# A change to a kernel

A Trainium2 kernel in raw Bass. Each change is traced through the code before it is run; then its result is given, and at the end why.

## The inputs

The reference program's inputs, by name, type and shape:

~~~text
L0_attn_x: float32 [4, 1024, 256]
L0_attn_w_qkv: float32 [768, 256]
L0_attn_w_out: float32 [256, 256]
L0_ffn_wqkv: float32 [2, 256, 1536]
L0_ffn_q_scale: float32 [2, 64]
L0_ffn_k_scale: float32 [2, 64]
L0_ffn_wo: float32 [2, 512, 256]
L0_ffn_ln_g: float32 [2, 256]
L0_ffn_ln_b: float32 [2, 256]
L0_ffn_w1: float32 [2, 256, 1364]
L0_ffn_b1: float32 [2, 1364]
L0_ffn_w2: float32 [2, 682, 256]
L0_ffn_b2: float32 [2, 256]
~~~

## The kernel

This version passes the check below. Parts that the changes do not touch are left out, as marked.

~~~python
from contextlib import ExitStack
import numpy as np
import concourse.bass as bass
from concourse import mybir
F32 = mybir.dt.float32
F32R = mybir.dt.float32r
ALU = mybir.AluOpType
ACT = mybir.ActivationFunctionType
AX_X = mybir.AxisListType.X
P = 128
B, L, D = 4, 1024, 256
KD = D // P
TILES = L // P
G_HEADS, G_DIM = 16, 16
UNITS = B * G_HEADS // 2
SPLIT = 4 * G_DIM
CH = 512
EPS = 1e-5
STORES = 4 * KD + KD
def flat(ap):
# ... lines 21 to 27 stand in the diff
        sem = lambda n: ctx.enter_context(nc.semaphore(n))
        ident = sb("a_ident", [P, P])
        wqkv = sb("a_wqkv", [P, KD, 3 * D])
        table = sb("a_rope", [P, TILES, 2, G_DIM])
        x_in = sb("x_in", [P, 2, 4, D])
        stats = sb("stats", [P, 2, 4, 6])
        moments = sb("moments", [P, 2, 4, 2])
        half = sb("half", [P, 4])
        rstd = sb("rstd", [P, 2, 4])
        xn = sb("xn", [P, 2, 4, D])
        xs = sb("xs", [P, 2, KD, CH])
        roped = sb("roped", [P, 2, 2 * D])
        turned = sb("turned", [P, 2, 2 * D])
        qkr = sb("qkr", [P, 2, 2 * D])
        split = sb("split", [P, 2, 4, 2, CH], F32R)
        v_sb = sb("v_sb", [P, 2, 4, D])
        ps_x = [ps(f"ps_x{k}", [P, CH]) for k in range(KD)]
        ps_qk = [ps(f"ps_qk{k}", [P, CH]) for k in range(2)]
        ps_v = [ps(f"ps_v{k}", [P, CH]) for k in range(2)]
        ps_t = [ps(f"ps_t{k}", [P, CH]) for k in range(2)]
        dve_passed, pool_passed = sem("a_dve_passed"), sem("a_pool_passed")
        consts_in = sem("consts_in")
        x_loaded = [sem(f"x_loaded{c}") for c in range(2)]
        half_set = sem("half_set")
        stats_done = sem("stats_done")
        moments_done = sem("moments_done")
        eps_added = sem("eps_added")
        rstd_done = sem("rstd_done")
        xn_done = sem("xn_done")
        x_turned = sem("x_turned")
        xs_done = sem("xs_done")
        xnt_done = sem("xnt_done")
        qk_mm = sem("qk_mm")
        v_mm = sem("v_mm")
        v_copied = sem("v_copied")
        rope_cos = sem("rope_cos")
        rope_sin = sem("rope_sin")
        rope_sum = sem("rope_sum")
# ... lines 66 to 72 stand in the diff
                def load(i, c):
                    src = x[bass.ds(i, 1), c * CH:(c + 1) * CH, :].rearrange("o (t p) n -> p (o t) n", p=P)
                    sp.dma_start(x_in[:, c, :, :], src).then_inc(x_loaded[c], 16)
                def store(i, c):
                    sp.wait_ge(low_done, 8 * i + 4 * c + 4)
                    for part, dram in ((0, qs_dram), (1, ks_dram)):
                        for f in range(KD):
                            for s in range(2):
                                dst = dram[bass.ds(2 * i + f, 1), :, s, :, c * CH:(c + 1) * CH].rearrange("o h d n -> (o h) d n")
                                sp.dma_start(dst, split[:, c, 2 * part + f, s, :].bitcast(F32)).then_inc(stored[c], 16)
                    sp.wait_ge(v_copied, 8 * i + 4 * c + 4)
                    for f in range(KD):
                        dst = v_dram[bass.ds(2 * i + f, 1), c * 4:c * 4 + 4, :, :].rearrange("o t p n -> p (o t) n")
                        sp.dma_start(dst, v_sb[:, c, :, f * P:(f + 1) * P]).then_inc(stored[c], 16)
                load(0, 0)
                sp.dma_start(ident[:, :], ident_in).then_inc(consts_in, 16)
                sp.dma_start(wqkv[:, :, :], wqkv_t.rearrange("(k p) n -> p k n", p=P)).then_inc(consts_in, 16)
                sp.dma_start(table[:, :, :, :], rope.rearrange("(t p) s n -> p t s n", p=P)).then_inc(consts_in, 16)
                load(0, 1)
                def load_next(i):
                    for c in range(2):
                        sp.wait_ge(xn_done, 8 * i + 4 * c + 4)
                        load(i + 1, c)
                load_next(0)
                with sp.Fori(0, B - 2) as i:
                    store(i, 0)
                    load_next(i + 1)
                    store(i, 1)
# ... lines 101 to 108 stand in the diff
                nc.gpsimd.memset(xnt[:, :, :, 0:1], 0.0).then_inc(half_set, 1)
                pool.wait_ge(half_set, 2)
                def inverse_deviation(i, c):
                    pool.wait_ge(moments_done, 8 * i + 4 * c + 4)
                    apart(pool, pool_passed)
                    nc.gpsimd.tensor_scalar(rstd[:, c, :], moments[:, c, :, 1], EPS, None, ALU.add).then_inc(eps_added, 1)
                    pool.wait_ge(eps_added, 2 * i + c + 1)
                    nc.gpsimd.tensor_tensor(rstd[:, c, :], rstd[:, c, :], half[:, :], ALU.pow).then_inc(rstd_done, 1)
                def body(i, last):
                    for c in range(2):
                        pool.wait_ge(xs_done, 4 * i + 2 * c + 2)
                        apart(pool, pool_passed)
                        for k in range(KD):
                            nc.gpsimd.tensor_copy(xnt[:, k, bass.ds(2 * i + c, 1), 1:].rearrange("p o n -> p (o n)"),
                                                  xs[:, c, k, :]).then_inc(xnt_done, 1)
                        if c == 0:
                            nc.gpsimd.tensor_copy(xnt[:, :, bass.ds(2 * i + 1, 1), 0:1].rearrange("p k o n -> p k (o n)"),
                                                  xs[:, 0, :, CH - 1:]).then_inc(xnt_done, 1)
                        for t in range(4 * c, 4 * c + 4):
                            pool.wait_ge(rope_sin, 8 * i + t + 1)
                            if t >= 2:
                                pool.wait_ge(qk_turned, 8 * i + t - 1)
                            elif not isinstance(i, int) or i:
                                pool.wait_ge(qk_turned, 8 * i + t - 1)
                            nc.gpsimd.tensor_tensor(qkr[:, t % 2, :], roped[:, t % 2, :], turned[:, t % 2, :],
                                                    ALU.add).then_inc(rope_sum, 1)
                            if not last and t in (1, 4):
                                inverse_deviation(i + 1, t // 4)
                inverse_deviation(0, 0)
                inverse_deviation(0, 1)
                if wt:
                    pool.wait_ge(rstd_done, 2)
                    wt.clear(nc)
                body(0, False)
                with pool.Fori(1, B - 1) as i:
                    body(i, False)
                body(B - 1, True)
            @block.vector
            def _(dve):
                def normalise(i, c):
                    dve.wait_ge(x_loaded[c], 16 * i + 16)
                    for t in range(4):
# ... lines 151 to 162 left out
                def rotate(i, t, first):
# ... lines 164 to 166 left out
                    src = ps_qk[t % 2][:, :].rearrange("p (h n) -> p h n", n=G_DIM)
                    cos = table[:, t, 0, :].rearrange("p (o n) -> p o n", o=1).broadcast_to([P, 2 * G_HEADS, G_DIM])
                    sin = table[:, t, 1, :].rearrange("p (o n) -> p o n", o=1)
                    a = roped[:, t % 2, :].rearrange("p (h n) -> p h n", n=G_DIM)
                    r = turned[:, t % 2, :].rearrange("p (h n) -> p h n", n=G_DIM)
                    hd = G_DIM // 2
# ... lines 173 to 200 left out
                with dve.Fori(1, B - 1) as i:
                    body(i, False, False)
                body(B - 1, False, True)
            @block.scalar
            def _(act):
# ... lines 206 to 212 left out
                def body(i, first, last):
                    if first:
                        take_x(i, 0, True)
                    for t in range(TILES):
                        c = t // 4
                        if t % 4 == 0 and not first:
                            act.wait_ge(stored[c], 16 * STORES * i)
# ... lines 220 to 229 left out
                with act.Fori(1, B - 1) as i:
                    body(i, False, False)
                body(B - 1, False, True)
            @block.tensor
            def _(pe):
                def turn_x(i, c, first):
                    pe.wait_ge(xn_done, 8 * i + 4 * c + 4)
                    if c or not first:
                        pe.wait_ge(xs_done, 4 * i + 2 * c)
                    for k in range(KD):
                        for t in range(4):
                            mm = nc.tensor.transpose(ps_x[k][:, t * P:(t + 1) * P], xn[:, c, t, k * P:(k + 1) * P], ident[:, :])
                        mm.then_inc(x_turned, 1)
                def project(i, t, first):
                    c, s = t // 4, slice((t % 4) * P, (t % 4 + 1) * P)
                    if t % 4 == 0:
                        pe.wait_ge(xs_done, 4 * i + 2 * c + 2)
                    if t >= 2 or not first:
                        pe.wait_ge(rope_sin, 8 * i + t - 1)
                        pe.wait_ge(v_copied, 8 * i + t - 1)
                    for k in range(KD):
                        mm = nc.tensor.matmul(ps_qk[t % 2][:, :], xs[:, c, k, s], wqkv[:, k, 0:2 * D], start=(k == 0), stop=(k == KD - 1))
                    mm.then_inc(qk_mm, 1)
                    for k in range(KD):
                        mm = nc.tensor.matmul(ps_v[t % 2][:, 0:D], xs[:, c, k, s], wqkv[:, k, 2 * D:], start=(k == 0), stop=(k == KD - 1))
                    mm.then_inc(v_mm, 1)
                def turn_qk(i, t, first):
                    pe.wait_ge(rope_sum, 8 * i + t + 1)
                    if t >= 2 or not first:
                        pe.wait_ge(low_done, 8 * i + t - 1)
                    for f in range(4):
                        mm = nc.tensor.transpose(ps_t[t % 2][:, f * P:(f + 1) * P], qkr[:, t % 2, f * P:(f + 1) * P], ident[:, :])
                    mm.then_inc(qk_turned, 1)
                def body(i, first, last):
                    if first:
                        turn_x(i, 0, True)
                    for t in range(TILES):
                        project(i, t, first)
                        if t == 2:
                            turn_x(i, 1, first)
                        if t == TILES - 1 and not last:
                            turn_x(i + 1, 0, False)
                        if t:
                            turn_qk(i, t - 1, first)
                        elif not first:
                            turn_qk(i - 1, TILES - 1, False)
                    if last:
                        turn_qk(i, TILES - 1, False)
                pe.wait_ge(consts_in, 48)
                body(0, True, False)
# ... lines 280 to 286 stand in the diff
        sem = lambda n: ctx.enter_context(nc.semaphore(n))
        NB = 4
# ... lines 289 to 299 stand in the diff
        max_hl = sb("max_hl", [P, 2, 2, TILES], F32R)
        max_rows = sb("max_rows", [4 * TILES, P])
        o_sb = sb("o_sb", [P, 2, CH])
        ps_st = [ps(f"ps_st{j}", [P, L]) for j in range(2)]
        ps_m = [ps(f"ps_m{k}", [P, CH]) for k in range(3)]
        ps_o = ps("ps_o", [P, CH])
        pool_passed = sem("g_pool_passed")
        ident_loaded = sem("g_ident_loaded")
        v_ones = sem("v_ones")
        k_ones = sem("k_ones")
        qk_in = [sem(f"qk_in{u}") for u in range(NB)]
        v_loaded = sem("v_loaded")
        v_placed = sem("v_placed")
        rows_zeroed = sem("rows_zeroed")
        m_ready = sem("m_ready")
        m_used = sem("m_used")
        max_found = sem("max_found")
        max_high = sem("max_high")
        split_done = sem("split_done")
        turned = sem("turned_maxima")
        rows_out = sem("rows_out")
        rows_in = [sem(f"rows_in{u}") for u in range(NB)]
        st_ready = sem("st_ready")
        exp_done = sem("exp_done")
        pv_done = sem("pv_done")
        o_copied = sem("o_copied")
        o_stored = [sem(f"o_stored{c}") for c in range(2)]
        HALF = 2 * TILES
        USES = 2 * HALF
        LEAD = USES + HALF
        M_BANKS = 3
        TURN = 6
        ITERS = UNITS // NB
        def place(base, k):
            return (base + HALF + k) % USES if isinstance(base, int) else k
        def bank(base, k):
            return ps_m[place(base, k) % M_BANKS]
        def before(base, k):
            return USES % M_BANKS if place(base, k) < USES % M_BANKS else M_BANKS
        with nc.Block() as block:
            @block.sync
            def _(sp):
                def load(i, u):
                    for j in range(2):
                        head = 2 * u + j
                        src = qs_dram[bass.ds(i, 1), head, :, :, :].rearrange("o s d n -> (o s d) n")
                        sp.dma_start(q_st[u][j][0:SPLIT, :].bitcast(F32),
                                     src.unsqueeze(0).broadcast_to([2, 2 * G_DIM, L])).then_inc(qk_in[u], 16)
                        for s in range(2):
                            src = ks_dram[bass.ds(i, 1), head, s, :, :].rearrange("o d n -> (o d) n")
                            sp.dma_start(k_st[u][j][2 * s * G_DIM:2 * (s + 1) * G_DIM, :].bitcast(F32),
                                         src.unsqueeze(0).broadcast_to([2, G_DIM, L])).then_inc(qk_in[u], 16)
                def load_v(i):
                    sp.dma_start(v_in[:, :, :], v_dram[bass.ds(i, 1), :, :, :].rearrange("o t p n -> p (o t) n")).then_inc(v_loaded, 16)
                def place_rows(i, u):
                    sp.wait_ge(rows_out, NB * i + u + 1)
                    for j in range(2):
                        sp.dma_start(q_st[u][j][SPLIT:ROWS, :].bitcast(F32),
                                     max_rows[j * 2 * TILES:(j + 1) * 2 * TILES, :]).then_inc(rows_in[u], 16)
                def store_o(i, u):
                    sp.wait_ge(o_copied, NB * i + u + 1)
                    dst = o_dram[bass.ds(NB * i + u, 1), :, :].rearrange("o p n -> (o p) n")
                    sp.dma_start(dst, o_sb[:, u % 2, :]).then_inc(o_stored[u % 2], 16)
                def body(i, first, last):
                    for u in range(NB):
                        if u:
                            store_o(i, u - 1)
                        elif not first:
                            store_o(i - 1, NB - 1)
                        if u < NB - 1:
                            place_rows(i, u + 1)
                        elif not last:
                            place_rows(i + 1, 0)
                        if not last:
                            if u == 0:
                                sp.wait_ge(v_placed, TILES * (i + 1))
                                load_v(i + 1)
                            sp.wait_ge(st_ready, 2 * TILES * (NB * i + u) + 2 * TILES)
# ... lines 378 to 387 stand in the diff
                wt.load_small(nc, sp)
                wt.load_wo(sp, 0)
                wt.load_w2(sp, 0)
                sp.wait_ge(wt.raw, 32)
                wt.load_wqkv(sp, 0)
                wt.load_w1(sp, 0)
                body(0, True, False)
                with sp.Fori(1, ITERS - 1) as i:
                    body(i, False, False)
                body(ITERS - 1, False, True)
                for c in range(2):
                    sp.wait_ge(o_stored[c], UNITS // 2 * 16)
            @block.gpsimd
            def _(pool):
                def zero_rows(u, end):
                    for j in range(2):
                        nc.gpsimd.memset(q_st[u][j][SPLIT:end, :].bitcast(F32), 0.0).then_inc(rows_zeroed, 1)
                for u in range(NB):
                    zero_rows(u, PADDED)
                pool.wait_ge(rows_zeroed, 2 * NB)
                for cols in (slice(0, 1), slice(1 + G_DIM, 2 * G_DIM)):
                    nc.gpsimd.memset(v_st[:, :, :, cols], 1.0).then_inc(v_ones, 1)
                def place_v(i, kt):
                    pool.wait_ge(v_loaded, 16 * i + 16)
                    apart(pool, pool_passed)
                    nc.gpsimd.tensor_copy(v_st[:, kt, :, 1:1 + G_DIM], v_in[:, kt, :].rearrange("p (e n) -> p e n", n=G_DIM)).then_inc(v_placed, 1)
                def split_maxima(n):
                    pool.wait_ge(max_found, n + 1)
                    if not isinstance(n, int) or n:
                        pool.wait_ge(turned, n)
                    nc.gpsimd.tensor_tensor(max_hl[:, :, 0, :], row_max[:, :, :], zeros[:, :, :], ALU.add).then_inc(max_high, 1)
                    pool.wait_ge(max_high, n + 1)
                    nc.gpsimd.tensor_tensor(max_hl[:, :, 1, :], row_max[:, :, :], max_hl[:, :, 0, :], ALU.subtract).then_inc(split_done, 1)
                def body(i, last):
                    for u in range(NB):
                        n = NB * i + u
                        if not last or u + 1 < NB:
                            pool.wait_ge(rows_zeroed, 2 * UNITS if last else 2 * (NB + n))
                            pool.wait_ge(v_placed, TILES * (i + 1))
                            split_maxima(n + 1)
                        if not last:
                            if u == NB - 1:
                                for kt in range(TILES - 1):
                                    pool.wait_ge(pv_done, TILES * n + kt + 1)
                                    place_v(i + 1, kt)
                            pool.wait_ge(st_ready, 2 * TILES * n + 2 * TILES)
                            pool.wait_ge(split_done, n + 2)
                            if u == NB - 1:
                                pool.wait_ge(v_placed, TILES * (i + 2) - 1)
                            apart(pool, pool_passed)
                            zero_rows(u, ROWS)
                            if isinstance(i, int):
                                pool.wait_ge(rows_zeroed, 2 * (NB + n + 1))
                                wt.split_part(nc, pool, u)
                            if u == NB - 1:
                                pool.wait_ge(pv_done, TILES * n + TILES)
                                pool.wait_ge(rows_zeroed, 2 * (NB + n + 1))
                                place_v(i + 1, TILES - 1)
                nc.gpsimd.memset(zeros[:, :, :], 0.0).then_inc(v_ones, 1)
                pool.wait_ge(v_ones, 3)
                for kt in range(TILES):
                    place_v(0, kt)
                split_maxima(0)
# ... lines 451 to 455 left out
            def _(pe):
                def maxima_scores(base, use, u, qt, j, h):
                    if not isinstance(base, int) or base + use >= M_BANKS:
                        pe.wait_ge(m_used, base + use + 1 - before(base, use))
                    nc.tensor.matmul(bank(base, use)[:, :], q_st[u][j][:, qt * P:(qt + 1) * P],
                                     k_st[u][j][:, h * CH:(h + 1) * CH], start=True, stop=True).then_inc(m_ready, 1)
# ... lines 462 to 471 left out
                def turn_maxima(n, kt):
# ... lines 473 to 475 left out
                    nc.tensor.transpose(ps_st[0][0:4 * TILES, 0:P], max_hl[:, :, :, :].rearrange("p a b c -> p (a b c)").bitcast(F32),
                                        ident[:, :]).then_inc(turned, 1)
                def scores(n, kt, u, j, more):
# ... lines 479 to 483 left out
                    for h in range(2):
                        mm = nc.tensor.matmul(ps_st[j][:, h * CH:(h + 1) * CH], k_st[u][j][:, kt * P:(kt + 1) * P],
                                              q_st[u][j][:, h * CH:(h + 1) * CH], start=True, stop=True)
                    mm.then_inc(st_ready, 1)
                def product(n, kt, u):
                    pe.wait_ge(exp_done, 2 * TILES * n + 2 * kt + 2)
                    if kt == 0 and (not isinstance(n, int) or n):
                        pe.wait_ge(o_copied, n)
                    for j in range(2):
                        for h in range(2):
                            r = 32 * (2 * j + h)
                            mm = nc.tensor.matmul(ps_o[r:r + 32, :], v_st[:, kt, 2 * u + j, :],
                                                  probs[:, kt % 4, j, h * CH:(h + 1) * CH], start=(kt == 0), stop=(kt == TILES - 1))
                    mm.then_inc(pv_done, 1)
                def body(i, first, last):
                    for u in range(NB):
                        n = NB * i + u
                        base = LEAD + USES * n
                        i1, u1 = (i, u + 1) if u + 1 < NB else (i + 1, 0)
                        i2, u2 = (i, u + 2) if u + 2 < NB else (i + 1, u + 2 - NB)
                        more1, more2 = not last or u + 1 < NB, not last or u + 2 < NB
                        pe.wait_ge(rows_in[u], 32 * i + 32)
                        for kt in range(TILES):
                            if kt < 4:
                                m = [(4 * kt + e, u1, 4 + kt, e // 2, e % 2) for e in range(4)] if more1 else []
                            else:
                                m = [(HALF + 4 * (kt - 4) + e, u2, kt - 4, e // 2, e % 2) for e in range(4)] if more2 else []
                                if kt == 4 and more2:
                                    operands_in(i2, u2)
                            if kt == TURN and more1:
                                turn_maxima(n, kt)
                            early = 2 if kt == TURN else 1
                            for j in range(2):
                                for e in (range(early) if j == 0 else range(early, 2)):
                                    if m:
                                        maxima_scores(base, *m[e])
                                scores(n, kt, u, j, more1)
                            if m:
                                maxima_scores(base, *m[2])
                            if u == (1 if kt == 0 else 0):
                                pe.wait_ge(v_placed, TILES * i + (kt - 1) % TILES + 1)
                            if kt:
                                product(n, kt - 1, u)
                            elif u:
                                product(n - 1, TILES - 1, u - 1)
                            elif not first:
                                product(n - 1, TILES - 1, NB - 1)
                            if m:
# ... lines 532 to 540 stand in the diff
                with pe.Fori(1, ITERS - 1) as i:
                    body(i, False, False)
                body(ITERS - 1, False, True)
            @block.vector
            def _(dve):
                def take_maxima(base, k, par, tile, count=1):
                    for e in range(4 * count):
                        dve.wait_ge(m_ready, base + k + e + 1)
                        nc.vector.tensor_reduce(maxima[:, par, e // 2 % 2, tile + e // 4, e % 2:e % 2 + 1], bank(base, k + e)[:, :],
                                                AX_X, ALU.max).then_inc(m_used, 1)
                def join_maxima(n, par, uses):
                    dve.wait_ge(m_used, uses)
                    if not isinstance(n, int) or n:
                        dve.wait_ge(split_done, n)
                    nc.vector.tensor_reduce(row_max[:, :, :], maxima[:, par, :, :, :], AX_X, ALU.max).then_inc(max_found, 1)
                def body(i, last):
                    for u in range(NB):
                        n = NB * i + u
                        base = LEAD + USES * n
                        if not last or u + 1 < NB:
                            take_maxima(base, 0, (u + 1) % 2, 4, 4)
                        if not last or u + 2 < NB:
                            take_maxima(base, HALF, u % 2, 0)
                        if not last or u + 1 < NB:
                            join_maxima(n + 1, (u + 1) % 2, base + HALF)
                        if not last or u + 2 < NB:
                            take_maxima(base, HALF + 4, u % 2, 1, 3)
                def set_ones(u):
                    for j in range(2):
                        nc.vector.memset(k_st[u][j][SPLIT:PADDED, :].bitcast(F32), -1.0).then_inc(k_ones, 1)
                set_ones(0)
                set_ones(1)
                take_maxima(0, 0, 0, 0, 8)
                join_maxima(0, 0, USES)
                take_maxima(0, USES, 1, 0, 4)
                set_ones(2)
                set_ones(3)
                body(0, False)
                with dve.Fori(1, ITERS - 1) as i:
                    body(i, False)
                body(ITERS - 1, True)
            @block.scalar
            def _(act):
                def take_rows(n, i, u):
                    act.wait_ge(turned, n + 1)
                    if u:
                        act.wait_ge(rows_in[u - 1], 32 * i + 32)
                    elif not isinstance(i, int) or i:
                        act.wait_ge(rows_in[NB - 1], 32 * i)
                    nc.scalar.copy(max_rows[:, :], ps_st[0][0:4 * TILES, 0:P]).then_inc(rows_out, 1)
                def copy_o(n, i, u):
                    act.wait_ge(pv_done, TILES * (n + 1))
                    if not isinstance(i, int) or 2 * i + u // 2:
                        act.wait_ge(o_stored[u % 2], 16 * (2 * i + u // 2))
                    nc.scalar.copy(o_sb[:, u % 2, :], ps_o[:, :]).then_inc(o_copied, 1)
                def body(i, first, last):
                    for u in range(NB):
                        n = NB * i + u
                        for kt in range(TILES):
                            for j in range(2):
                                act.wait_ge(st_ready, 2 * TILES * n + 2 * kt + j + 1)
                                if not isinstance(n, int) or TILES * n + kt >= 4:
                                    act.wait_ge(pv_done, TILES * n + kt - 3)
                                nc.scalar.activation(probs[:, kt % 4, j, :], ps_st[j][:, :], ACT.Exp,
                                                     scale=float(G_DIM) ** -0.5).then_inc(exp_done, 1)
                            if kt == TURN - 1 and (not last or u + 1 < NB):
                                take_rows(n + 1, i if u + 1 < NB else i + 1, (u + 1) % NB)
                            if kt == 0:
                                if u:
                                    copy_o(n - 1, i, u - 1)
                                elif not first:
# ... lines 612 to 617 stand in the diff
                    body(i, False, False)
                body(ITERS - 1, False, True)
DEPTH = 2
HEADS, HDIM = 8, 64
INNER = HEADS * HDIM
HID = int(D * 4 * 2 / 3)
CHUNKS = B * L // CH
WPC = CH // P
WINDOWS = CHUNKS * WPC
FT = HID // P
TAIL = HID - FT * P
TAIL_AT = 64
LAST = DEPTH * CHUNKS
QK_SCALE = 8.0
MASKED = -3.0e38
class Weights:
    def __init__(self, ctx, nc, wqkv, wo, ln_g, ln_b, w1, b1, w2, b2, mask_in, ident_in):
        sb = lambda n, s, d=F32: ctx.enter_context(nc.sbuf_tensor(n, s, d))
        per = lambda n, s: [sb(f"{n}{l}", s) for l in range(DEPTH)]
        sem = lambda n: ctx.enter_context(nc.semaphore(n))
        self.dram = dict(wqkv=wqkv, wo=wo, ln_g=ln_g, ln_b=ln_b, w1=w1, b1=b1, w2=w2, b2=b2, mask=mask_in, ident=ident_in)
        self.wqkv = [sb(f"wqkv_{n}", [P, KD, 3 * INNER], F32R) for n in ("high", "low")]
        self.w1 = [sb(f"w1_{n}", [P, KD, (2 * FT + 1) * P], F32R) for n in ("high", "low")]
        self.wo = sb("wo_l", [P, INNER // P, D])
        self.w2 = sb("w2_l", [P, FT + 1, D])
        self.lnp = per("lnp_l", [P, 2, KD])
        self.b1 = per("b1_l", [P, 2, FT + 1])
        self.b2 = per("b2_l", [P, KD])
        self.mask = sb("l_mask", [P, 4, P])
        self.ident = sb("l_ident", [P, P])
        self.mean_w = sb("mean_w", [P, P])
        self.parity = sb("parity", [P, 2])
        self.wqkv_dram = nc.dram_tensor("wqkv_raw", (DEPTH, D, 3 * INNER), F32, kind="Internal").ap()
        self.w1_dram = nc.dram_tensor("w1_raw", (DEPTH, D, 2 * HID), F32, kind="Internal").ap()
        self.raw = sem("raw")
        self.wqkv_high, self.wqkv_low = sem("wqkv_high"), sem("wqkv_low")
        self.w1_high, self.w1_low = sem("w1_high"), sem("w1_low")
        self.set = sem("w_set")
        self.small_in = sem("small_in")
        self.wqkv_in, self.wo_in, self.w1_in, self.w2_in = sem("wqkv_in"), sem("wo_in"), sem("w1_in"), sem("w2_in")
    SETS = 6
    SMALLS = 16 * (3 + 7 * DEPTH)
# ... lines 660 to 693 left out
    def load_small(self, nc, sp):
        get = lambda dst, src: sp.dma_start(dst, src).then_inc(self.small_in, 16)
        b1, b2, ln_g, ln_b = (self.dram[n] for n in ("b1", "b2", "ln_g", "ln_b"))
        get(self.ident[:, :], self.dram["ident"])
# ... lines 698 to 708 left out
def local_layers(nc, wt, xpos, q_scale, k_scale, xnt):
    with ExitStack() as ctx:
        sb = lambda n, s, d=F32: ctx.enter_context(nc.sbuf_tensor(n, s, d))
        ps = lambda n: ctx.enter_context(nc.psum_tensor(n, [P, CH], F32))
        sem = lambda n: ctx.enter_context(nc.semaphore(n))
# ... lines 714 to 807 left out
        with nc.Block() as block:
# ... lines 809 to 841 left out
            def _(pe):
# ... lines 843 to 856 left out
                def turn_probs(W, p):
                    pe.wait_ge(p_ready, 4 * (W - 2) + p + 1)
                    ring_wait(W, PT + p)
                    for j in range(2):
                        for s in range(2):
                            mm = nc.tensor.transpose(ring[(PT + p) % 2][:, (2 * j + s) * P:(2 * j + s + 1) * P],
                                                     probs[:, 2 * p + j, s * P:(s + 1) * P], wt.ident[:, :])
# ... lines 864 to 877 left out
                def turn_qk(W, s):
# ... lines 879 to 881 left out
                    for p in range(HEADS // 2):
                        mm = nc.tensor.transpose(ring[r % 2][:, p * P:(p + 1) * P], qk_n[:, s, p * P:(p + 1) * P], wt.ident[:, :])
# ... lines 884 to 1112 left out
            def _(dve):
                def take_h(g, n):
                    if not isinstance(g, int) or g:
                        dve.wait_ge(v_mm, WPC * g)
                    src = lambda k, s: xnt[:, k, bass.ds(n, 1), s].rearrange("p o n -> p (o n)")
# ... lines 1118 to 1167 left out
                def x_chunk(n, k, s):
                    return xnt[:, k, bass.ds(n, 1), s].rearrange("p o n -> p (o n)")
# ... lines 1170 to 1210 left out
                def carry(g, n):
                    for m in range(KD):
                        dve.wait_ge(ffn_taken[1 - m], (g - 2) * USES[1 - m] + W2 + m + 1)
                    nc.vector.tensor_scalar(xnt[:, :, bass.ds((n + 1) % CHUNKS, 1), 0:1].rearrange("p k o n -> p k (o n)"),
                                            xnt[:, :, bass.ds(n, 1), CH:CH + 1].rearrange("p k o n -> p k (o n)"),
# ... lines 1216 to 1286 left out
def combine(nc, x, w_out_t, ident_in, spread_in, xnt, o_dram, out):
    with ExitStack() as ctx:
        sb = lambda n, s: ctx.enter_context(nc.sbuf_tensor(n, s, F32))
        ps = lambda n: ctx.enter_context(nc.psum_tensor(n, [P, CH], F32))
        sem = lambda n: ctx.enter_context(nc.semaphore(n))
        SUMS = 4 * KD * 4
        ident = sb("c_ident", [P, P])
# ... lines 1294 to 1320 left out
        with nc.Block() as block:
            @block.sync
            def _(sp):
                def load_sums(b):
                    src = o_dram.rearrange("(b u) (s r) n -> b (u s) r n", b=B, r=2 * G_DIM)[bass.ds(b, 1), :, 0, :].rearrange("o g n -> (o g) n")
                    sp.dma_start(sums[:, :], src).then_inc(sums_in, 16)
                def load_o(b, c):
                    for f in range(KD):
                        src = o_dram.rearrange("(i u) (j h r) n -> i h (u j) r n", u=4, j=2, h=2)
                        src = src[bass.ds(2 * b + f, 1), c, :, 1:1 + G_DIM, :].rearrange("o g r n -> (o g) r n")
# ... lines 1331 to 1342 left out
                sp.dma_start(ident[:, :], ident_in).then_inc(consts_in, 16)
# ... lines 1344 to 1346 left out
                with sp.Fori(0, B - 1) as b:
# ... lines 1348 to 1356 left out
                for c in range(2):
                    store(B - 1, c)
                for c in range(2):
                    sp.wait_ge(out_stored[c], 16 * B)
            @block.scalar
            def _(act):
                with act.Fori(0, B) as b:
                    for c in range(2):
                        for k in range(KD):
                            ins = nc.scalar.activation(silu[:, c, k, :], xnt[:, k, bass.ds(2 * b + c, 1), 1:].rearrange("p o n -> p (o n)"), ACT.Silu)
# ... lines 1367 to 1369 left out
            def _(dve):
# ... lines 1371 to 1406 left out
                with dve.Fori(1, B - 1) as b:
                    body(b, False, False)
                body(B - 1, False, True)
            @block.tensor
            def _(pe):
# ... lines 1412 to 1426 left out
                def turn(b, c, first):
# ... lines 1428 to 1430 left out
                    for m in range(2):
                        for t in range(2):
                            for k in range(KD):
                                s = slice((2 * m + t) * P, (2 * m + t + 1) * P)
                                mm = nc.tensor.transpose(ps_t[c][m][:, t * D + k * P:t * D + (k + 1) * P], gated[:, c, k, s], ident[:, :])
# ... lines 1436 to 1438 left out
                    spread_sums(b, 1, False)
                    turn(b, 0, first)
                    project(b, 1, False)
                    if not last:
                        spread_sums(b + 1, 0, False)
                    turn(b, 1, first)
                pe.wait_ge(consts_in, 48)
                spread_sums(0, 0, True)
                body(0, True, False)
                with pe.Fori(1, B - 1) as b:
                    body(b, False, False)
                body(B - 1, False, True)
def rope_table():
    half = G_DIM // 2
    freq = np.float32(1.0) / np.float32(10000.0) ** (np.arange(half, dtype=np.float32) / np.float32(half))
    angle = np.arange(L, dtype=np.float32)[:, None] * freq[None, :]
    c, s = np.cos(angle.astype(np.float64)), np.sin(angle.astype(np.float64))
    return np.stack([np.concatenate([c, c], 1), np.concatenate([-s, s], 1)], 1).astype(np.float32)
def xpos_table():
    idx = np.arange(0, HDIM, 2, dtype=np.float32)
    freq = np.float32(1.0) / np.float32(10000.0) ** (idx / np.float32(HDIM))
    angle = (np.arange(L, dtype=np.float32)[:, None] * freq[None, :]).astype(np.float64)
    base = (idx.astype(np.float64) + 0.4 * HDIM) / (1.4 * HDIM)
    scale = base[None, :] ** ((np.arange(L) - L // 2) / (P / 2.0))[:, None]
    c, s = np.cos(angle), np.sin(angle)
    cat = lambda a, b: np.concatenate([a, b], 1)
    return np.stack([cat(c * scale, c * scale) * QK_SCALE, cat(-s * scale, s * scale) * QK_SCALE,
                     cat(c / scale, c / scale), cat(-s / scale, s / scale)], 1).astype(np.float32)
def window_masks():
    r, c = np.arange(P)[:, None], np.arange(P)[None, :]
    return np.stack([np.full((P, P), MASKED), np.where(c >= r, 0.0, MASKED), np.where(c <= r, 0.0, MASKED)]).astype(np.float32)
def sum_spread():
    f, c, m = np.meshgrid(np.arange(KD), np.arange(2), np.arange(P), indexing="ij")
    row = 2 * (P // G_DIM) * f + 2 * (m // G_DIM) + c
    return (np.arange(P)[:, None, None, None] == row[None]).astype(np.float32)
def gated_attention_kernel(nc, x, w_qkv_t, w_out_t, wqkv, q_scale, k_scale, wo, ln_g, ln_b, w1, b1, w2, b2,
                           rope, xpos, masks, ident, spread, out):
    with ExitStack() as ctx:
        internal = lambda n, s: nc.dram_tensor(n, s, F32, kind="Internal").ap()
        xnt = ctx.enter_context(nc.sbuf_tensor("xnt", [P, KD, CHUNKS, 1 + CH], F32))
        qs_dram = internal("qs", (2 * B, 8, 2, G_DIM, L))
# ... lines 1480 to 1489 stand in the diff
        'L0_ffn_ln_b', 'L0_ffn_w1', 'L0_ffn_b1', 'L0_ffn_w2', 'L0_ffn_b2']
_TURNED = ('L0_attn_w_qkv', 'L0_attn_w_out')
_OUTS = [((4, 1024, 256), 'float32')]
def kernel(**inputs):
    import numpy as _np
    import concourse.bacc as _bacc
    from concourse import mybir as _mybir
    from concourse.bass_utils import run_bass_kernel_spmd as _run
    nc = _bacc.Bacc("TRN2", target_bir_lowering=False, num_devices=1)
    arrays, args = {}, []
    tables = {'rope': rope_table(), 'xpos': xpos_table(), 'masks': window_masks(), 'ident': _np.eye(P, dtype=_np.float32),
              'spread': sum_spread()}
    laid_out = [(n, _np.ascontiguousarray(_np.asarray(inputs[n]).T if n in _TURNED else inputs[n])) for n in _INS] + list(tables.items())
    for name, a in laid_out:
        arrays[f"in_{name}_dram"] = a
        args.append(nc.dram_tensor(f"in_{name}_dram", a.shape, _mybir.dt.from_np(a.dtype), kind="ExternalInput").ap())
    for i, (shape, dtype) in enumerate(_OUTS):
        dt = _mybir.dt.from_np(_np.dtype(dtype))
        args.append(nc.dram_tensor(f"out_{i}_dram", shape, dt, kind="ExternalOutput").ap())
    gated_attention_kernel(nc, *args)
    r = _run(nc, [arrays], core_ids=[0])
    got = tuple(r.results[0][f"out_{i}_dram"] for i in range(len(_OUTS)))
    return got[0]
~~~

## The check

Each version is built for the chip and then run in the instruction-level simulator with its race detector on. The run must end, and the outputs must be finite and agree with the reference within bounds. A version can fail by a data race, a semaphore race, a deadlock, NaN or inf, wrong values, a read of memory that it has not written, or a refusal by the build. The simulator fills memory that was never written with NaN and refuses most reads of bytes that still belong to an earlier tile.

## Change 1, to the kernel above

~~~diff
--- before.py
+++ after.py
@@ -21,7 +21,7 @@
     return ap.rearrange("o p n -> (o p) n")
 def apart(eng, passed):
     eng.sem_inc(passed, 1)
-def prepare_tokens(nc, wt, x, wqkv_t, rope, ident_in, xnt, qs_dram, ks_dram, v_dram):
+def prepare_tokens(nc, wt, x, wqkv_t, rope, ident_in, xnt, qs_dram, ks_dram, v_dram, stored):
     with ExitStack() as ctx:
         sb = lambda n, s, d=F32: ctx.enter_context(nc.sbuf_tensor(n, s, d))
         ps = lambda n, s: ctx.enter_context(nc.psum_tensor(n, s, F32))
@@ -66,7 +66,6 @@
         qk_turned = sem("qk_turned")
         high_done = sem("high_done")
         low_done = sem("low_done")
-        stored = [sem(f"stored{c}") for c in range(2)]
         with nc.Block() as block:
             @block.sync
             def _(sp):
@@ -101,8 +100,6 @@
                 for i in (B - 2, B - 1):
                     for c in range(2):
                         store(i, c)
-                for c in range(2):
-                    sp.wait_ge(stored[c], B * STORES * 16)
             @block.gpsimd
             def _(pool):
                 nc.gpsimd.memset(half[:, :], -0.5).then_inc(half_set, 1)
@@ -280,7 +277,7 @@
                 with pe.Fori(1, B - 1) as i:
                     body(i, False, False)
                 body(B - 1, False, True)
-def global_attention(nc, wt, ident_in, qs_dram, ks_dram, v_dram, o_dram):
+def global_attention(nc, wt, ident_in, qs_dram, ks_dram, v_dram, stored, o_dram):
     with ExitStack() as ctx:
         sb = lambda n, s, d=F32: ctx.enter_context(nc.sbuf_tensor(n, s, d))
         ps = lambda n, s: ctx.enter_context(nc.psum_tensor(n, s, F32))
@@ -289,11 +286,12 @@
         ROWS = SPLIT + 2
         PADDED = 96
         ident = sb("g_ident", [P, P])
-        q_st = [[sb(f"q_st{u}{j}", [PADDED, L], F32R) for j in range(2)] for u in range(NB)]
-        k_st = [[sb(f"k_st{u}{j}", [PADDED, L], F32R) for j in range(2)] for u in range(NB)]
-        v_in = sb("v_in", [P, TILES, P])
+        stacks = lambda u: [[sb(f"{n}_st{u}{j}", [PADDED, L], F32R) for j in range(2)] for n in "qk"]
+        first_stacks = [stacks(u) for u in range(2)]
         v_st = sb("v_st", [P, TILES, 2 * NB, 2 * G_DIM])
         probs = sb("probs", [P, 4, 2, L])
+        q_st, k_st = zip(*(first_stacks + [stacks(u) for u in range(2, NB)]))
+        v_in = sb("v_in", [P, TILES, P])
         maxima = sb("maxima", [P, 2, 2, TILES, 2])
         row_max = sb("row_max", [P, 2, TILES])
         zeros = sb("zeros", [P, 2, TILES])
@@ -378,10 +376,15 @@
                             load(i + 1, u)
                     if last:
                         store_o(i, NB - 1)
-                sp.dma_start(ident[:, :], ident_in).then_inc(ident_loaded, 16)
+                for c in range(2):
+                    sp.wait_ge(stored[c], 16 * STORES * (B - 1))
                 for u in range(NB):
                     load(0, u)
+                    if u == 0:
+                        sp.dma_start(ident[:, :], ident_in).then_inc(ident_loaded, 16)
                 load_v(0)
+                for c in range(2):
+                    sp.wait_ge(stored[c], 16 * STORES * B)
                 sp.wait_ge(wt.set, wt.SETS)
                 wt.copy_raw(sp)
                 place_rows(0, 0)
@@ -532,9 +535,9 @@
                                 maxima_scores(base, *m[3])
                         if last and u == NB - 1:
                             product(n, TILES - 1, u)
-                pe.wait_ge(ident_loaded, 16)
                 for half in range(2):
                     half_maxima(0, HALF * half, 0, 0, half)
+                pe.wait_ge(ident_loaded, 16)
                 turn_maxima(-1, 0)
                 half_maxima(0, USES, 0, 1, 0)
                 body(0, True, False)
@@ -612,6 +615,8 @@
                                     copy_o(n - 1, i - 1, NB - 1)
                     if last:
                         copy_o(NB * i + NB - 1, i, NB - 1)
+                for c in range(2):
+                    act.wait_ge(stored[c], 16 * STORES * B)
                 take_rows(0, 0, 0)
                 body(0, True, False)
                 with act.Fori(1, ITERS - 1) as i:
@@ -1480,10 +1485,11 @@
         ks_dram = internal("ks", (2 * B, 8, 2, G_DIM, L))
         v_dram = internal("v", (2 * B, TILES, P, P))
         o_dram = internal("o", (UNITS, P, CH))
+        stored = [ctx.enter_context(nc.semaphore(f"stored{c}")) for c in range(2)]
         with ExitStack() as layers:
             wt = Weights(layers, nc, wqkv, wo, ln_g, ln_b, w1, b1, w2, b2, masks, ident)
-            prepare_tokens(nc, wt, x, w_qkv_t, rope, ident, xnt, qs_dram, ks_dram, v_dram)
-            global_attention(nc, wt, ident, qs_dram, ks_dram, v_dram, o_dram)
+            prepare_tokens(nc, wt, x, w_qkv_t, rope, ident, xnt, qs_dram, ks_dram, v_dram, stored)
+            global_attention(nc, wt, ident, qs_dram, ks_dram, v_dram, stored, o_dram)
             local_layers(nc, wt, xpos, q_scale, k_scale, xnt)
         combine(nc, x, w_out_t, ident, spread, xnt, o_dram, out)
 _INS = ['L0_attn_x', 'L0_attn_w_qkv', 'L0_attn_w_out', 'L0_ffn_wqkv', 'L0_ffn_q_scale', 'L0_ffn_k_scale', 'L0_ffn_wo', 'L0_ffn_ln_g',
~~~

### Trace

Step 1. The hunks, in order.
- `prepare_tokens` takes `stored` as a parameter and no longer creates the two semaphores.
- The closing `sp.wait_ge(stored[c], B * STORES * 16)` of its sync block is removed.
- `global_attention` takes `stored`.
- SBUF order in `global_attention`: `q_st`/`k_st` of u=0,1 first, then `v_st`, `probs`, then stacks of u=2,3, then `v_in`.
- Sync prologue: waits for 16*STORES*(B-1), issues `load(0, u)` for u=0..3 with `ident` after u=0, then `load_v(0)`, then waits for 16*STORES*B.
- PE: `ident_loaded` wait moved behind two `half_maxima` calls.
- ACT: waits for `stored` before `take_rows(0, 0, 0)`.
- Top level: `stored` is created outside and passed to both phases.

Step 2. Counts. `store(i, c)` issues 2*2*2 = 8 DMAs from `split` and 2 from `v_sb`, ten in all, which equals STORES = 4*2+2. Each adds 16, so 160 per image and chunk. After image 2 the value is 480 and after image 3 it is 640. The new thresholds are 480 and 640.

Step 3. Can image 3's increments meet the 480 wait while image 2's are missing? ACT runs `act.wait_ge(stored[c], 16 * STORES * i)` with i=3, that is 480, at t=0 and t=4. SP issues image 3's stores only after `sp.wait_ge(low_done, 8 * i + 4 * c + 4)`. The line that increments `low_done` is left out. If ACT's split work precedes it, 480 was already reached before image 3's first store, and the count is unambiguous. At 640 every increment is in. No fault is found in the printed counts.

Step 4. DRAM. `load(0, u)` reads row 0 of `qs_dram` and `ks_dram`, and `load_v(0)` reads row 0 of `v_dram`. `store(i, c)` writes rows 2i and 2i+1, so row 0 belongs to image 0, complete at 480. Image 3 writes rows 6 and 7. `load(1, u)` comes after the 640 wait on the same queue. DRAM is ordered.

Step 5. The removed wait was also what kept `split` and `v_sb` alive until their stores had read them. What is now placed on those bytes? Both phases allocate from the same point, after `xnt` and the weights. Bytes per partition in `prepare_tokens`, alignment padding left out:
- a_ident 512 -> 512; wqkv 2*768*4 = 6144 -> 6656; table 1024 -> 7680; x_in 8192 -> 15872
- stats 192 -> 16064; moments 64 -> 16128; half 16 -> 16144; rstd 32 -> 16176
- xn 8192 -> 24368; xs 8192 -> 32560; roped 4096 -> 36656; turned -> 40752; qkr -> 44848
- split 2*4*2*512*4 = 32768, at [44848, 77616)
- v_sb 8192, at [77616, 85808)

Step 6. The same for `global_attention` after the change.
- g_ident 512 -> 512
- stacks of u=0,1: each tensor holds 1024*4 = 4096, eight of them 32768 -> 33280
- v_st 8*8*32*4 = 8192 -> 41472
- probs 4*2*1024*4 = 32768, at [41472, 74240)
- stacks of u=2: q_st20 [74240, 78336), q_st21 [78336, 82432), k_st20 [82432, 86528), k_st21 [86528, 90624)
- stacks of u=3 up to 107008, then v_in up to 111104

Small alignment padding cannot close a gap of 11568 bytes between 74240 and 85808.

Step 7. Stacks 0 and 1 and `v_st` end at 41472, below 44848, so their early writes are clear of the stores' sources. `probs` lies over `split`, but it is written only by ACT's Exp, behind `act.wait_ge(stored[c], 16 * STORES * B)`. Does any early write touch [44848, 85808) otherwise? The u=2 stacks do: q_st20 covers, to within alignment padding, the last 3376 bytes of `split` (chunk 1, index 3) and the first 720 of `v_sb`; q_st21 and k_st20 cover the rest of `v_sb`.

Step 8. Writers of those bytes. On SP, `load(0, 2)` writes q_st20, q_st21 and k_st20 on partitions 0 to 63 before the 640 wait. On pool, `zero_rows(u, PADDED)` runs for u=0..3 at block start with no wait printed before it, and for u=2 it memsets partitions 64 to 95 of [74240, 82432). On DVE, `set_ones(2)` writes k_st20 on partitions 64 to 95. It follows maxima of units 0 and 1, and no wait for `stored` at 640 stands ahead of it.

Step 9. Readers. Image 3, chunk 1: `sp.dma_start(dst, split[:, c, 2 * part + f, s, :]...)` reads all 128 partitions, up to byte 77616. `sp.dma_start(dst, v_sb[:, c, :, f * P:(f + 1) * P])` reads [77616, 85808) over both chunks. After the deletion SP leaves the first block once these are issued. Does a block boundary settle them? An engine barrier orders instructions that the sequencers have issued; the Trainium skill's DMA page on completion says that the ordering available is the full semaphore increment. The 480 wait carries none of image 3's ten increments.

Step 10. Could SP queue order save the load against the store? The same page gives only start order, and finished reads of earlier descriptors, within one queue of one SDMA engine, and nothing across the 16. The load's first dimension is a broadcast of 2, so k is at most 2, while the stores span 128 partitions and 16 engines. Engines 2 to 15 may still be reading. Pool's memset is on another engine altogether and has no such order at all. The suspicion stands: a write over bytes that a pending DMA reads.

Step 11. Remaining places. PE: the first `half_maxima` calls use only stacks and PSUM; `turn_maxima(-1, 0)`, the first printed reader of `ident`, still follows `pe.wait_ge(ident_loaded, 16)`. ACT: `max_rows` lies after `v_in`, above 85808. `zip` yields `q_st[u][j]` and `k_st[u][j]` with the old indexing. The SBUF total is unchanged, since only the order moved. `copy_raw` and `place_rows` stay behind 640.

Step 12. The weakest part of the design is u=2's stacks at 74240, inside the area that image 3's stores still read. Pool's memset of q_st20 and SP's `load(0, 2)` have no ordering with them. Wrong values in `v_dram` row 6 or 7 could follow, but the unordered access pair is met first. The forecast is a data race in SBUF.

Verdict before the run: it fails with a data race (chance of passing: 7 in 100).

### Result

The version failed with a data race.

~~~text
RaceCondition: Single-core race (core 0)
WRITE(q_st20) without proper synchronization with prior op READ(v_sb) that updates stored0 to 624, but this WRITE only waited on stored0 >= 480. The prior op is SDMA packets on HWDGE queue of SP (qSPDynamicHW) engines 0,1,2,3,4,5,6,7,8,9,10,11,12,13,14,15 (#79 on engine 0).
Prior Instruction I-206 :  SP DMACopy wait:S[v_copied]>=28 out=[dt.float32@v_set+786432:[[128, 128], [16384, 4], [1, 128]]] in=[dt.float32@v_sb_set:[[2048, 128], [256, 4], [1, 128]]] queue=qSPDynamicHW mode=Copy oob_is_err=True cce_op=AluOpType.bypass single_packet=False ant_dge_precooked=True  update:S[stored0]+=16
Current Instruction I-1690 :  PL Memset out=[dt.float32@q_st20_set+65536:[[1024, 32], [1, 1024]]] mode=Const constant=0  update:S[rows_zeroed]++1
  Fil
~~~

## Trying a fix

Steps 7 to 12 found this: Pool's memset of q_st20 (I-1690), ordered only behind stored0 >= 480, meets image 3's v_sb read (I-206), whose increment makes 624. Every writer of the u=2 stacks, on SP, Pool and DVE, needs 640 on both semaphores.

~~~diff
--- before.py
+++ after.py
@@ -379,5 +379,5 @@
                 for c in range(2):
                     sp.wait_ge(stored[c], 16 * STORES * (B - 1))
-                for u in range(NB):
+                for u in range(2):
                     load(0, u)
                     if u == 0:
@@ -386,4 +386,6 @@
                 for c in range(2):
                     sp.wait_ge(stored[c], 16 * STORES * B)
+                for u in range(2, NB):
+                    load(0, u)
                 sp.wait_ge(wt.set, wt.SETS)
                 wt.copy_raw(sp)
@@ -407,4 +409,7 @@
                         nc.gpsimd.memset(q_st[u][j][SPLIT:end, :].bitcast(F32), 0.0).then_inc(rows_zeroed, 1)
                 for u in range(NB):
+                    if u == 2:
+                        for c in range(2):
+                            pool.wait_ge(stored[c], 16 * STORES * B)
                     zero_rows(u, PADDED)
                 pool.wait_ge(rows_zeroed, 2 * NB)
@@ -577,4 +582,6 @@
                 join_maxima(0, 0, USES)
                 take_maxima(0, USES, 1, 0, 4)
+                for c in range(2):
+                    dve.wait_ge(stored[c], 16 * STORES * B)
                 set_ones(2)
                 set_ones(3)
~~~

At 640 all stores of image 3 have read `split` and `v_sb`, so the u=2 writes on SP, Pool and DVE follow them. Units 0 and 1 and `v_in` still load early, on bytes clear of the stores. All stores are issued before the block, so the new waits cannot deadlock, and the layout is unchanged. The risk left is a second fault behind the first, such as a semaphore race on the 480 wait, which rests partly on left-out lines. Chance of passing: 85 in 100.

The patched version passed the check.

The pass bears out the cause. The order cures the fault but exceeds what the bytes need. Units 2 and 3 lose their early loads. Pool's wait also holds back `zero_rows(3, PADDED)`, the `v_ones` memsets, `place_v` and `split_maxima(0)`. "Every writer" and "both semaphores" are too wide: `k_st21` starts at 86528, clear of the stores, and `k_st20` meets only `v_sb`'s chunk 1, from about 81700, so `stored[1]` suffices there. The SP and DVE waits were not tested alone; the patched version was not run on a chip.

## Why change 1 failed

The deciding rule, from the Trainium skill's DMA page and the message, is that a count short of a DMA's full semaphore increment does not show that DMA done. Before the change, the closing `sp.wait_ge(stored[c], B * STORES * 16)` held the first phase open until its stores had read `split` and `v_sb`.

A chip is exposed too: nothing orders the memset after the engines' reads, so `v_dram` could receive zeros. That was not run.

The trace in hindsight. Steps 6 to 9 decided it: the byte map and Pool's unguarded memset gave exactly the reported pair. The recounts of 480 and 640 hold, and those of 11568, 3376 and 720 bytes hold to within alignment padding.

Step 12 is too wide where it gives `load(0, 2)` no ordering with the stores. As step 10 allows, a write on one ring comes after an earlier packet's read on that ring; only the reads on other engines are unordered with it. Step 10's 16 engines hold for the `v_sb` stores, as the message shows. The `split` stores have a destination whose outermost dimension is the 8 heads, which by the skill's rule confines them to at most 8 engines.

Step 3 rested on the left-out line that increments `low_done`. The patched version keeps the 480 wait, so the checker found no ambiguity in it. Step 11 rested partly on the left-out body of `half_maxima`.

The other early writers named, `load(0, 2)` and `set_ones(2)`, were not reported separately. The patched version keeps those overlaps in the byte map and puts the writes behind 640, so no run shows whether either would have been reported alone.

To carry over. When a phase's closing wait on DMA stores is moved or deleted, map both phases' SBUF bytes, and for every early write over a store's source find a wait for the full completion count of that store, or of a later DMA of the same queue that runs on all of that store's engines. A later DMA packet on the same ring as the read is ordered without one.
